# A change to a kernel

A Trainium2 kernel in raw Bass. Each change is traced through the code before it is run; then its result is given, and at the end why.

## The inputs

From the reference program:

~~~python
kernel_name = 'mk_adaln_ffn_d2_seqx_r4_790d44'
~~~

The reference program's inputs, by name, type and shape:

~~~text
x: float32 [4, 512, 512]
fside_BxSxS_0: float32 [4, 512, 512]
cond_512: float32 [4, 128]
L0_cond_w: float32 [512]
L0_cond_u: float32 [512]
L0_ffn_router_scale: float32 [512]
L0_ffn_gate_w: float32 [512, 8]
L0_ffn_gate_up: float32 [8, 512, 1024]
L0_ffn_down: float32 [8, 512, 512]
L0_ffn_per_expert_scale: float32 [8]
L1_cond_w: float32 [512]
L1_cond_u: float32 [512]
L1_ffn_Wg: float32 [512, 8]
L1_ffn_w1: float32 [8, 512, 2048]
L1_ffn_w2: float32 [8, 2048, 512]
~~~

## The kernel

This version passes the check below. Parts that the changes do not touch are left out, as marked.

~~~python
from contextlib import ExitStack
import numpy as np
import concourse.bass as bass
from concourse import mybir
F32 = mybir.dt.float32
F32R = mybir.dt.float32r
BF16 = mybir.dt.bfloat16
I32 = mybir.dt.int32
U32 = mybir.dt.uint32
ALU = mybir.AluOpType
ACT = mybir.ActivationFunctionType
AX = mybir.AxisListType
P = 128
B, T, D = 4, 512, 512
S = B * T
NT = S // P
KD = D // P
TB = T // P
E = 8
NQ = B * KD
# ... lines 21 to 26 left out
HROWS = S + P
# ... lines 28 to 32 left out
NTX = CAP // P
# ... lines 34 to 37 left out
NZ = 3
XRD = 2
E30 = float(np.exp(np.float64(30.0)))
CLIP = 30.0
assert NG * P == ROWS and 2 * S // P + E - 1 <= NG
ROUTE_A, ROUTE_B = NT // 2 + 2, NT // 2 + 5
ROUTE = ((0, 0, NT), (1, 0, NT // 2), (1, NT // 2, NT))
def static_wait(eng, sem, value):
# ... lines 46 to 52 stand in the diff
            return ctx.enter_context(nc.sbuf_tensor(name, shape, dt))
        def sem(name):
            return ctx.enter_context(nc.semaphore(name))
        hbuf = [nc.dram_tensor(f"hbuf{l}", (HROWS, D), F32, kind="Internal").ap() for l in range(2)]
# ... lines 57 to 59 left out
        ident = sb("ident", [P, P], F32)
# ... lines 61 to 83 left out
        gate = [par[:, 5 * KD + l * KD * E:5 * KD + (l + 1) * KD * E].rearrange("p (k e) -> p k e", k=KD)
                for l in range(2)]
        gate0s = sb("gate0s", [P, KD, E], F32)
        tsum = sb("tsum", [P, B], F32)
        tf = sb("tf", [P, B], F32)
        half = sb("half", [P, B], F32)
        gsc = sb("gsc", [P, B], F32)
        ew = sb("ew", [P, 2, KD], F32)
        dcy = sb("dcy", [P, 2, KD], F32)
        ssq = sb("ssq", [P, NT], F32)
        rms = sb("rms", [P, NT], F32)
        rstd = sb("rstd", [P, NT], F32)
        lgs = sb("lgs", [P, NT, E], F32)
# ... lines 97 to 113 left out
        first = sb("first", [P, 1], F32)
# ... lines 115 to 128 left out
        def at(kb, name, shape, dt):
            nbytes = int(np.prod(shape[1:])) * (2 if dt == BF16 else 4)
            off = int(kb * 1024)
# ... lines 132 to 149 stand in the diff
            return w[:, bass.ds(n, 1), :, :].rearrange("p o k f -> p (o k) f")
        wplace = cmp_m[:, :, :].rearrange("p e j -> p (e j)")[:, 0:NTAB].bitcast(I32)
        xr = [at(96 + 2 * i, f"xr{i}", [P, D], F32) for i in range(XRD)]
# ... lines 153 to 181 left out
        def w2c(w, p):
            return w[p][:, KD * HC:].rearrange("p (s d) -> p s d", s=2)
        bank = [ctx.enter_context(nc.psum_tensor(f"bank{i}", [P, 512], F32)) for i in range(8)]
# ... lines 185 to 190 stand in the diff
        GP, UP, TX, TA, YD, TRD = bank[0], bank[1], bank[2], bank[3], bank[4], bank[5]
        HB, TXF = [bank[5], bank[6]], bank[7]
        TXS = [bank[7], bank[6]]
# ... lines 194 to 200 stand in the diff
        s_hs = [sem(f"h_stored{i}") for i in range(2)]
        s_tab, s_more = sem("tile_tables"), sem("row_counts")
        s_oh, s_idxp, s_idx = sem("slot_one_hots"), sem("slot_tokens_summed"), sem("slot_tokens")
        s_wv, s_wtp, s_wt = sem("weight_terms"), sem("slot_weights_summed"), sem("slot_weights")
        s_const = sem("pool_constants")
        s_vset = sem("vector_setup_steps")
        s_aset = sem("scalar_setup_steps")
        s_sig = sem("sigmoid_x")
        s_kin = [sem(f"k_in{i}") for i in range(2)]
        s_e1, s_e20, s_e21 = sem("exp_k"), sem("exp_k_u0"), sem("exp_k_u1")
        s_eko = [sem(f"ek_stored{i}") for i in range(2)]
# ... lines 212 to 222 stand in the diff
        s_ms, s_rms = sem("mean_square"), sem("rms")
        s_vr = sem("vector_routing_steps")
        s_ex = sem("router_exp")
# ... lines 226 to 239 left out
        c_ekv, c_nf, c_nb, c_df, c_db = (sem("D_" + n) for n in ("ekv", "nf", "nb", "df", "db"))
        c_dd, c_dv, c_s1, c_s2, c_den = (sem("D_" + n) for n in ("dd", "dv", "s1", "s2", "den"))
        c_num, c_rat, c_tr, c_rt, c_out = (sem("D_" + n) for n in ("num", "rat", "tr", "rt", "ratio_stored"))
# ... lines 243 to 253 left out
        end_c = [sem(f"routing_ended{l}") for l in range(2)]
        end_d = sem("layer0_ended")
        end_f = sem("layer1_ended")
        def stage_ended(eng, s, of=5):
            eng.drain().then_inc(s, 1)
            eng.wait_ge(s, of)
        block = ctx.enter_context(nc.Block())
        @block.sync
# ... lines 262 to 320 stand in the diff
                static_wait(sp, d_lgu, t - 1)
                sp.dma_start(rgu[p][:, :, :].rearrange("p k f -> p (k f)"),
                             gu[bass.ds(e, 1)].rearrange("o p f -> (o p) f"), cond=c,
                             bounds_check="skip_entire_dma").then_inc(d_rgu[p], 16)
            def load_dn(t, p):
                e = sp.value_load(eidi[0:1, bass.ds(t, 1)], min_val=0, max_val=E - 1)
                c = sp.value_load(chgi[0:1, bass.ds(t, 1)], min_val=0, max_val=1)
                static_wait(sp, d_ldn, t - 1)
# ... lines 329 to 393 left out
        def _(pl):
# ... lines 395 to 398 left out
            g.memset(ones[:, :], 1.0).then_inc(s_const, 1)
            g.memset(one8[:, :], 1.0).then_inc(s_const, 1)
            g.memset(tick[:, :], 0.0).then_inc(s_const, 1)
            g.iota(iota_i[:, :], [[1, P]], base=0, channel_multiplier=0).then_inc(s_const, 1)
            g.iota(part_i[:, :], [[0, 1]], base=0, channel_multiplier=1).then_inc(s_const, 1)
            pl.wait_ge(s_const, 7)
            g.affine_select(out=ident[:, :], in_=ident[:, :], compare_op=ALU.not_equal, fill=1.0, base=0,
                            pattern=[[-1, P]], channel_multiplier=1).then_inc(s_const, 1)
            g.affine_select(out=tri[:, :], in_=tri[:, :], compare_op=ALU.is_gt, fill=0.0, base=0,
                            pattern=[[1, P]], channel_multiplier=-1).then_inc(s_const, 1)
            g.tensor_copy(iota_t[:, :], iota_i[:, 0:NTAB]).then_inc(s_const, 1)
            g.tensor_copy(iota_c[:, :], iota_i[:, :]).then_inc(s_const, 1)
            g.tensor_copy(part[:, :], part_i[:, :]).then_inc(s_const, 1)
            pl.wait_ge(s_const, 12)
            g.tensor_copy(iota_e[:, :], iota_t[:, 0:E]).then_inc(s_const, 1)
            g.tensor_scalar(iota_m[:, :], iota_t[:, 0:NT], float(P), None, ALU.mult).then_inc(s_const, 1)
            g.tensor_scalar(padrow[:, :], part[:, :], float(S), None, ALU.add).then_inc(s_const, 1)
            for k in range(2):
                g.tensor_scalar(jrel[:, k * NT:(k + 1) * NT], iota_t[:, 0:NT], float(-NT), None, ALU.add)\
# ... lines 418 to 451 stand in the diff
                if t >= XRD:
                    pl.wait_ge(d_tx, t - XRD + 1)
                g.indirect_dma_start(xr[n][:, :], None, hbuf[0][:, :],
                                     bass.IndirectOffsetOnAxis(idx[0][:, t:t + 1], 0),
                                     bounds_check=HROWS - 1, oob_is_err=False).then_inc(d_xr[n], 16)
            def scatter_d(t):
                pl.wait_ge(d_ye, t + 1)
                if t >= 1:
                    pl.wait_ge(d_yo, 16 * t)
                g.indirect_dma_start(out[:, :], bass.IndirectOffsetOnAxis(idx[0][:, t:t + 1], 0), yb[t % 2][:, :], None,
                                     bounds_check=HROWS - 1, oob_is_err=True, compute_op=ALU.add).then_inc(d_yo, 16)
            for t in range(XRD + 1):
                gather_d(t)
            pl.wait_ge(s_xo, 16 * B)
            def lo_dn(t, p):
                c = pl.value_load(chgi[0:1, bass.ds(t, 1)], min_val=0, max_val=1)
                pl.wait_ge(d_hdn, t + 1)
                static_wait(pl, d_ldn, t)
# ... lines 470 to 483 left out
                    g.tensor_tensor(cD["e21"][:, :], cD["dd"][:, :], cD["kT"][:, :], ALU.mult).then_inc(c_dv, 1)
# ... lines 485 to 490 left out
                    g.tensor_tensor(cD["nf"][:, :], cD["nf"][:, :], cD["nb"][:, :], ALU.add).then_inc(c_s1, 1)
                    pl.wait_ge(c_db, i + 1)
                    g.tensor_tensor(cD["df"][:, :], cD["df"][:, :], cD["db"][:, :], ALU.add).then_inc(c_s2, 1)
                    pl.wait_ge(c_s2, i + 1)
                    g.tensor_tensor(cD["dd"][:, :], cD["df"][:, :], cD["dd"][:, :], ALU.add).then_inc(c_den, 1)
# ... lines 496 to 546 left out
                scatter_f(E - 1, j)
            pl.wait_ge(f_yo, 16 * NG)
            stage_ended(pl, end_f)
        @block.scalar
        def _(act):
            s = nc.scalar
            act.wait_ge(s_vset, 1)
            s.activation(tf[:, :], tsum[:, :], ACT.Sigmoid).then_inc(s_aset, 1)
            act.wait_ge(s_par, 32)
            for l in range(2):
# ... lines 557 to 616 stand in the diff
                c = act.value_load(chgi[0:1, bass.ds(t, 1)], min_val=0, max_val=1)
                act.wait_ge(d_rgu[p], 16 * n_in)
                static_wait(act, d_gu, t - 1)
                static_wait(act, d_hgu, t)
# ... lines 621 to 624 left out
                s.activation(tick[0:1, 2:3], tick[0:1, 0:1], ACT.Copy).then_inc(d_hgu, 1)
            def hi_dn(t, p, n_in):
                c = act.value_load(chgi[0:1, bass.ds(t, 1)], min_val=0, max_val=1)
                act.wait_ge(d_rdn[p], 16 * n_in)
                static_wait(act, d_dn, t - 1)
                static_wait(act, d_hdn, t)
# ... lines 631 to 634 left out
                s.activation(tick[0:1, 4:5], tick[0:1, 0:1], ACT.Copy).then_inc(d_hdn, 1)
# ... lines 636 to 648 left out
            def stage_d(i, first, turn, nxt=True):
                for p in range(2):
# ... lines 651 to 660 left out
                    if p == 0 and turn:
                        act.wait_ge(c_tr, i - 1)
                        s.activation(rtb[:, :, :], quad(TRD), ACT.Copy).then_inc(c_rt, 1)
# ... lines 664 to 676 left out
            for j in range(NT):
                act.wait_ge(e_x[j % 8], 16 * (j // 8 + 1))
                if j >= 2:
# ... lines 680 to 689 stand in the diff
            hi_w(w1c, f_wh1, 0, 0, 1)
            stage_ended(act, end_c[1])
            softmax(2)
            hi_w(w2c, f_wh2, 0, 0, 1)
            def hi_xg(st, par_next, cols, txb):
                act.wait_ge(f_tx, st + 1)
                s.activation(XTh[:, par_next, :, cols], quad(txb), ACT.Copy).then_inc(f_xh, 1)
            def hi_h(f, p):
                act.wait_ge(f_h, f + 1)
                for h, (c, n) in enumerate(PART):
                    if h == 1:
                        static_wait(act, f_hl, 2 * f)
# ... lines 702 to 707 left out
            for G in range(NGRP):
# ... lines 709 to 726 left out
                if g == 3:
                    act.wait_ge(f_y, 4 * G + 4)
                    static_wait(act, f_yo, 16 * NTX * e)
                    for j in range(NTX):
                        s.activation(yo[j][:, :], bank[j][:, :], ACT.Copy,
                                     scale=wts[1][:, NTX * e + j:NTX * e + j + 1]).then_inc(f_ye, 1)
            stage_ended(act, end_f)
        @block.tensor
        def _(pe):
            m = nc.tensor
            def turn_rows(bank_, rows, np_=P, width=P):
# ... lines 738 to 766 stand in the diff
                m.matmul(RK[:, j0 * E:j1 * E], tri[:, :], msk[:, j0:j1, :].rearrange("p j e -> p (j e)"),
                         start=True, stop=False, skip_group_check=True)
                for j in range(j1 - 1):
# ... lines 770 to 777 left out
            def slot_tokens(n):
                l, j0, j1 = ROUTE[n]
                for k in range(2):
                    pe.wait_ge(s_oh, 2 * n + k + 1)
                    for j in range(j0, j1):
                        last = m.matmul(IDXB[l], ohlo[l][:, k, j, :],
                                        idxv[l][:, k, j, :, :].rearrange("p n g -> p (n g)"),
                                        start=(j0 == 0 and k == 0 and j == 0), stop=(j1 == NT and k == 1 and j == NT - 1),
                                        skip_group_check=True)
                if j1 == NT:
                    last.then_inc(s_idxp, 1)
            def slot_weights(n):
                l, j0, j1 = ROUTE[n]
                for k in range(2):
                    pe.wait_ge(s_wv, 2 * n + k + 1)
                    for j in range(j0, j1):
                        last = m.matmul(WTSB[l], ohlo[l][:, k, j, :],
                                        wtsv[l][:, k, j, :, :].rearrange("p n g -> p (n g)"),
                                        start=(j0 == 0 and k == 0 and j == 0), stop=(j1 == NT and k == 1 and j == NT - 1),
                                        skip_group_check=True)
# ... lines 798 to 838 left out
            def stage_d(i, first, turn, nxt=True):
# ... lines 840 to 847 left out
                if turn:
                    pe.wait_ge(c_rat, i - 1)
                    turn_rows(TRD, lambda j: cD["rat"][:, j * P:(j + 1) * P]).then_inc(c_tr, 1)
# ... lines 851 to 860 left out
            stage_d(NQ + 3, False, False, False)
            down(NG - 1, 1, *row_tile(NG - 1))
            stage_ended(pe, end_d)
# ... lines 864 to 872 stand in the diff
            slot_weights(1)
            stage_ended(pe, end_c[1])
            ranks(2)
            slot_tokens(2)
            slot_weights(2)
            def turn_xg(st, n, n_in, txb, before):
                pe.wait_ge(f_xg[n], 16 * n_in)
                static_wait(pe, f_xl, before)
                turn_rows(txb, lambda k: xg[n][:, k * P:(k + 1) * P]).then_inc(f_tx, 1)
            def hidden1(f, sub, wp, xp, four, five, not_four):
# ... lines 883 to 889 left out
                with pe.If(five):
                    static_wait(pe, f_hl, 2 * f)
# ... lines 892 to 897 left out
            def y_part(f, sub, wp, hp, zeroed, four, five, not_four):
# ... lines 899 to 901 left out
                def rows(j, c):
# ... lines 903 to 950 left out
                    stage_f(e, g, False, now, after)
                stage_f(e, 3, True, now, after)
            stage_ended(pe, end_f)
        @block.vector
        def _(dve):
            v = nc.vector
            dve.wait_ge(s_par, 32)
            v.tensor_reduce(tsum[:, :], rowp[:, 0:B * P].rearrange("p (b t) -> p b t", b=B), AX.X, ALU.add)\
             .then_inc(s_vset, 1)
            dve.wait_ge(s_aset, 1)
            v.tensor_scalar(half[:, :], tf[:, :], 0.5, 0.5, ALU.mult, ALU.add).then_inc(s_vset, 1)
# ... lines 962 to 967 stand in the diff
                     .then_inc(s_vset, 1)
# ... lines 969 to 1040 stand in the diff
                ins.then_inc(s_vr, 1)
                dve.wait_ge(s_vr, steps[0])
            def over_e(a):
                return a.unsqueeze(2).to_broadcast([P, a.shape[1], E])
# ... lines 1045 to 1058 stand in the diff
                v.tensor_tensor(lgs[:, js, :], lgs[:, js, :], over_e(mx[:, js]), ALU.subtract).then_inc(s_lx, 1)
                dve.wait_ge(s_ex, n + 1)
                link(v.tensor_reduce(sm[:, js], ex[:, js, :], AX.X, ALU.add))
# ... lines 1062 to 1074 left out
                v.tensor_tensor(msk[:, js, :], oh[:, 0, js, :], oh[:, 1, js, :], ALU.add).then_inc(s_mk, 1)
            def place(n):
                l, j0, j1 = ROUTE[n]
# ... lines 1078 to 1131 left out
            def one_hots(n):
                l, j0, j1 = ROUTE[n]
# ... lines 1134 to 1157 left out
            def weight_parts(n):
                l, j0, j1 = ROUTE[n]
# ... lines 1160 to 1181 left out
            def weight_terms(n):
                l, j0, j1 = ROUTE[n]
# ... lines 1184 to 1189 left out
            def weights_of_slots(l):
                dve.wait_ge(s_wtp, l + 1)
                link(v.tensor_copy(wts[l][:, :], WTSB[l][:, 0:NG]))
                link(v.tensor_tensor(wts[l][:, :], wts[l][:, :], WTSB[l][:, NG:2 * NG], ALU.add))
                v.tensor_tensor(wts[l][:, :], wts[l][:, :], WTSB[l][:, 2 * NG:3 * NG], ALU.add).then_inc(s_wt, 1)
            stage_ended(dve, end_c[0])
# ... lines 1196 to 1201 stand in the diff
            def lo_gu(t, p, half):
                c = dve.value_load(chgi[0:1, bass.ds(t, 1)], min_val=0, max_val=1)
                ks = slice(half * KD // 2, (half + 1) * KD // 2)
                if half == 0:
                    dve.wait_ge(d_hgu, t + 1)
                static_wait(dve, d_lgu, t)
# ... lines 1208 to 1220 left out
                v.tensor_tensor(cD["df"][:, :], cD["ek"][:, :], cD["kT"][:, :], ALU.mult).then_inc(c_ekv, 1)
                static_wait(dve, c_dm, q)
                v.scalar_tensor_tensor(cD["dd"][:, :], cD["e21"][:, :], E30, cD["ek"][:, :],
                                       ALU.min, ALU.subtract).then_inc(c_dd, 1)
# ... lines 1225 to 1248 left out
                v.scalar_tensor_tensor(cD["rat"][:, :], cD["num"][:, :], -1.0, cD["inv"][:, :],
                                       ALU.mult, ALU.mult).then_inc(c_rat, 1)
# ... lines 1251 to 1324 left out
            for G in range(NGRP):
# ... lines 1326 to 1335 left out
                if g == 3 and e + 1 < E:
                    for j in range(NTX):
                        dve.wait_ge(f_ye, NTX * e + j + 1)
                        v.memset(bank[j][:, :], 0.0).then_inc(f_yz, 1)
            stage_ended(dve, end_f)
def kernel(x, fside_BxSxS_0, cond_512, L0_cond_w, L0_cond_u, L0_ffn_router_scale, L0_ffn_gate_w,
# ... lines 1342 to 1349 left out
    def blocks(a, k):
        a = np.asarray(a)
        return a.reshape(a.shape[0], k, P, a.shape[2]).transpose(0, 2, 1, 3).reshape(a.shape[0], P, -1)
    w1 = np.asarray(L1_ffn_w1).reshape(E, KD, P, NC1, HC).transpose(0, 3, 2, 1, 4).reshape(E * NC1, P, KD * HC)
# ... lines 1354 to 1359 stand in the diff
        "rowpar": np.concatenate([np.asarray(cond_512).reshape(-1), np.asarray(L0_ffn_per_expert_scale)]),
        "gu": blocks(L0_ffn_gate_up, KD),
        "dn": blocks(L0_ffn_down, KD),
# ... lines 1363 to 1372 left out
~~~

## The check

Each version is built for the chip and then run in the instruction-level simulator with its race detector on. The run must end, and the outputs must be finite and agree with the reference within bounds. A version can fail by a data race, a semaphore race, a deadlock, NaN or inf, wrong values, a read of memory that it has not written, or a refusal by the build. The simulator fills memory that was never written with NaN and refuses most reads of bytes that still belong to an earlier tile. The race detector takes semaphore waits and drains, with what follows from them, as order. Queue order serves between TensorE's matmuls and transposes, except in the row-tile case below; on another engine it does not order a compute instruction's write after an earlier compute instruction's read, whatever the distance. It also counts as data races, when nothing orders them, two engines on one PSUM bank and 32-partition quadrant, reads included; two matmuls from different row tiles of one tiling mode into one bank and quadrant; and two Pool instructions in which different Q7 cores both read or both write the same 16 partitions, the cores being counted from each operand's start partition. A wait on an engine's compute instruction covers its earlier compute instructions. Most reads of SBUF or PSUM bytes last written under another tensor's name are refused, padding included.

## Change 1, to the kernel above

~~~diff
--- before.py
+++ after.py
@@ -46,7 +46,7 @@
     if isinstance(value, int) and value <= 0:
         return
     eng.wait_ge(sem, value)
-def adaln_moe_kernel(nc, x, fs_t, params, rowpar, gu, dn, wc, out):
+def adaln_moe_kernel(nc, x, x_t, fs_t, params, rowpar, gu, dn, wc, out):
     ctx = ExitStack()
     with ctx:
         def sb(name, shape, dt):
@@ -132,18 +132,20 @@
             assert arena0 + off + nbytes <= nc.sbuf_usable_end, (name, off + nbytes, nc.sbuf_usable_end - arena0)
             return nc.alloc_sbuf_tensor_at(name, shape, dt, offset=arena0 + off)
         h_rows = at(0, "h_rows", [P, NT, D], F32)
-        x_rows = at(32, "x_rows", [P, NT, D], F32)
+        sgT = at(32, "sgT", [P, NQ, T], F32)
         zero = at(64, "zero", [P, D], F32)
         iota_i = at(66, "iota_i", [P, P], I32)
         cmp_t = at(68, "cmp_t", [P, NTAB, E], F32)
         a_at = 72
         cA = {}
-        for n, deep in (("kT", 2), ("e1", 2), ("e20", 2), ("e21", 2), ("ek", 2), ("ekv", 2), ("nb", 2), ("db", 2),
-                        ("dv", 2), ("rat", 2), ("nf", 4), ("df", 4), ("dd", 4), ("r0", 4)):
+        for n, deep in (("kT", 4), ("e1", 2), ("e20", 4), ("e21", 2), ("ek", 2), ("ekv", 2), ("e2k", 4), ("nf", 2),
+                        ("nb", 2), ("df", 2), ("db", 2), ("dm", 2), ("r0", 2), ("t", 2), ("hT", 4)):
             cA[n] = at(a_at, "A_" + n, [P, deep, T], F32)
             a_at += 2 * deep
-        hT = [at(a_at, "hT0", [P, 2, KD, P], F32), at(104, "hT1", [P, 2, KD, P], F32)]
-        sqj = at(a_at + 4, "sqj", [P, D], F32)
+        diag = at(a_at, "diag", [P, NQ, P], F32)
+        hT1 = at(104, "hT1", [P, 2, KD, P], F32)
+        sqj = at(a_at + 8, "sqj", [P, D], F32)
+        dec0 = at(a_at + 10, "dec0", [P, B, KD], F32)
         wgu = at(0, "wgu", [P, 4, KD, 2 * F0], F32R)
         wdn = at(64, "wdn", [P, 4, KD, D], F32R)
         def place_of(w, n):
@@ -185,6 +187,7 @@
         dec = bank[7][:, 0:2 * B * KD].rearrange("p (l b c) -> p l b c", l=2, b=B)
         TR = [bank[0], bank[1]]
         HTB = [bank[2], bank[3]]
+        NUM, DEN = [bank[2], bank[3]], [bank[5], bank[6]]
         LGS, RK, TOT = [bank[4], bank[4], bank[7]], bank[5], bank[6]
         IDXB = [bank[6][:, 128:128 + 2 * NG], bank[0][:, 0:2 * NG]]
         WTSB = [bank[6][:, 256:256 + 3 * NG], bank[1][:, 0:3 * NG]]
@@ -194,7 +197,7 @@
         def quad(bk):
             return bk[:, :].rearrange("p (k f) -> p k f", k=4)
         s_par = sem("params_in")
-        s_x = sem("x_in")
+        s_x = [sem(f"x_in{b}") for b in range(B)]
         s_zero = sem("zero_made")
         s_zout = sem("zero_filled")
         s_xo = sem("x_to_out")
@@ -212,11 +215,11 @@
         s_euo = [sem(f"eu_stored{i}") for i in range(2)]
         s_ek, s_ekv = sem("ek_clipped"), sem("ekv_made")
         s_nf, s_nb, s_df, s_db = sem("num_forward"), sem("num_backward"), sem("den_forward"), sem("den_backward")
-        s_dd, s_dv = sem("bonus_den"), sem("bonus_num")
-        s_s1, s_s2, s_den = sem("num_sum"), sem("den_sum"), sem("den_made")
+        s_e2c, s_e2k = sem("bonus_clipped"), sem("bonus_num")
+        s_diag, s_dp, s_np = sem("decay_diagonal"), sem("den_summed"), sem("num_summed")
         s_dm, s_ln, s_r0, s_t, s_a = (sem(n) for n in ("den_bounded", "den_ln", "inverse", "den_inverse", "num_inverse"))
         c_dm, c_inv = sem("D_den_bounded"), sem("D_inverse")
-        s_num, s_rat, s_tr = sem("num_made"), sem("ratio_made"), sem("ratio_turned")
+        s_rat, s_hT, s_tr = sem("ratio_made"), sem("h_made"), sem("h_turned0")
         s_h = sem("h_part")
         s_ht, s_hte, s_lg = sem("h_turned"), sem("h_turned_copied"), sem("logits")
         s_sq = sem("h_squared")
@@ -262,59 +265,54 @@
         def _(sp):
             sp.dma_start(par[:, :], params).then_inc(s_par, 16)
             sp.dma_start(rowp[:, :], rowpar.partition_broadcast(P)).then_inc(s_par, 16)
-            def load_k(b, ct):
-                p, q = ct % 2, b * KD + ct
-                static_wait(sp, s_dv, q - 1)
-                static_wait(sp, s_e21, q - 1)
-                sp.dma_start(cA["kT"][:, p, :], fs_t[q]).then_inc(s_kin[p], 16)
-            def store_e(b, ct):
-                p, q = ct % 2, b * KD + ct
+            def load_k(q):
+                static_wait(sp, s_e2k, q - 3)
+                static_wait(sp, s_e21, q - 3)
+                sp.dma_start(cA["kT"][:, q % 4, :], fs_t[q]).then_inc(s_kin[q % 2], 16)
+            def store_e(q):
+                p = q % 2
                 sp.wait_ge(s_ek, q + 1)
                 sp.dma_start(ek_d[q], cA["ek"][:, p, :]).then_inc(s_eko[p], 16)
                 sp.wait_ge(s_e21, q + 1)
                 sp.dma_start(eu_d[q], cA["e21"][:, p, :]).then_inc(s_euo[p], 16)
             def load_x(b):
-                sp.dma_start(x_rows[:, b * TB:(b + 1) * TB, :], x[b * TB:(b + 1) * TB].rearrange("j p d -> p j d"))\
-                  .then_inc(s_x, 16)
-            load_k(0, 0)
-            load_k(0, 1)
-            load_x(0)
-            store_e(0, 0)
-            load_k(0, 2)
-            load_x(1)
-            store_e(0, 1)
-            load_k(0, 3)
-            load_x(2)
-            load_x(3)
-            sp.wait_ge(s_zero, 1)
-            for l in range(2):
-                sp.dma_start(hbuf[l][S:HROWS, :], zero[:, :]).then_inc(s_zout, 16)
-            sp.dma_start(out[S:HROWS, :], zero[:, :]).then_inc(s_zout, 16)
+                sp.dma_start(sgT[:, b * KD:(b + 1) * KD, :], x_t[b * KD:(b + 1) * KD].rearrange("q p t -> p q t"))\
+                  .then_inc(s_x[b], 16)
             def copy_x(b):
-                sp.dma_start(out[bass.ds(b * T, T), :], x[bass.ds(b * TB, TB)].rearrange("j p d -> (j p) d"))\
+                sp.dma_start(out[b * T:(b + 1) * T, :], x[b * TB:(b + 1) * TB].rearrange("j p d -> (j p) d"))\
                   .then_inc(s_xo, 16)
             def store_h(b):
                 sp.wait_ge(s_h, (b + 1) * KD)
-                sp.dma_start(hbuf[0][bass.ds(b * T, T), :].rearrange("(j p) d -> p j d", p=P),
-                             h_rows[:, bass.ds(b * TB, TB), :]).then_inc(s_hs[0], 16)
-            def stage_a(b):
-                for ct in range(KD):
-                    load_k(b, ct)
-                    store_e(b if ct >= 2 else b - 1, (ct + 2) % KD)
-                copy_x(b - 1)
-                store_h(b - 1)
-            with sp.Fori(1, B) as b:
-                stage_a(b)
-            store_e(B - 1, 2)
-            store_e(B - 1, 3)
-            copy_x(B - 1)
+                sp.dma_start(hbuf[0][b * T:(b + 1) * T, :].rearrange("(j p) d -> p j d", p=P),
+                             h_rows[:, b * TB:(b + 1) * TB, :]).then_inc(s_hs[0], 16)
+            load_k(0)
+            load_k(1)
+            load_x(0)
+            load_k(2)
+            load_x(1)
+            load_k(3)
+            for q in range(NQ):
+                b, ct = divmod(q, KD)
+                store_e(q)
+                if q + 4 < NQ:
+                    load_k(q + 4)
+                if q < 2:
+                    load_x(q + 2)
+                if q == 2:
+                    sp.wait_ge(s_zero, 1)
+                    for l in range(2):
+                        sp.dma_start(hbuf[l][S:HROWS, :], zero[:, :]).then_inc(s_zout, 16)
+                    sp.dma_start(out[S:HROWS, :], zero[:, :]).then_inc(s_zout, 16)
+                if ct == 3:
+                    copy_x(b)
+                    if b >= 1:
+                        store_h(b - 1)
             store_h(B - 1)
+            stage_ended(sp, end_c[0])
             for p in range(2):
                 sp.wait_ge(s_eko[p], 16 * NQ // 2)
                 sp.wait_ge(s_euo[p], 16 * NQ // 2)
-            sp.wait_ge(s_zout, 16 * NZ)
             sp.wait_ge(s_hs[0], 16 * B)
-            stage_ended(sp, end_c[0])
             def load_gu(t, p):
                 e = sp.value_load(eidi[0:1, bass.ds(t, 1)], min_val=0, max_val=E - 1)
                 c = sp.value_load(chgi[0:1, bass.ds(t, 1)], min_val=0, max_val=1)
@@ -418,34 +416,35 @@
                  .then_inc(s_const, 1)
             def carry_wait(c):
                 g.tensor_tensor(tick[0:1, c:c + 1], tick[0:1, 0:1], tick[0:1, 0:1], ALU.add)
-            def inverse_check(q, n):
+            def bonus(q):
+                p = q % 2
+                pl.wait_ge(s_e1, q + 1)
+                static_wait(pl, s_db, q - 1)
+                static_wait(pl, s_eko[p], 16 * (q // 2))
+                g.tensor_scalar(cA["ek"][:, p, :], cA["e1"][:, p, :], E30, None, ALU.min).then_inc(s_ek, 1)
+                static_wait(pl, s_nb, q - 1)
+                pl.wait_ge(s_ek, q + 1)
+                g.tensor_tensor(cA["ekv"][:, p, :], cA["ek"][:, p, :], cA["kT"][:, q % 4, :], ALU.mult)\
+                 .then_inc(s_ekv, 1)
+                pl.wait_ge(s_e20, q + 1)
+                g.tensor_scalar(cA["e20"][:, q % 4, :], cA["e20"][:, q % 4, :], E30, None, ALU.min).then_inc(s_e2c, 1)
+                static_wait(pl, s_np, q - 3)
+                pl.wait_ge(s_e2c, q + 1)
+                g.tensor_tensor(cA["e2k"][:, q % 4, :], cA["e20"][:, q % 4, :], cA["kT"][:, q % 4, :], ALU.mult)\
+                 .then_inc(s_e2k, 1)
+            def inverse_check(q):
                 pl.wait_ge(s_r0, q + 1)
-                g.tensor_tensor(cA["df"][:, n, :], cA["dd"][:, n, :], cA["r0"][:, n, :], ALU.mult).then_inc(s_t, 1)
-            def stage_a(b, first):
-                for ct in range(KD):
-                    p, q = ct % 2, b * KD + ct
-                    pl.wait_ge(s_dd, q + 1)
-                    static_wait(pl, s_num, q - 1)
-                    g.tensor_tensor(cA["dv"][:, p, :], cA["dd"][:, ct, :], cA["kT"][:, p, :], ALU.mult)\
-                     .then_inc(s_dv, 1)
-                    if not (first and ct < 2):
-                        inverse_check(q - 2, (ct + 2) % 4)
-                    pl.wait_ge(s_nb, q + 1)
-                    g.tensor_tensor(cA["nf"][:, ct, :], cA["nf"][:, ct, :], cA["nb"][:, p, :], ALU.add)\
-                     .then_inc(s_s1, 1)
-                    pl.wait_ge(s_db, q + 1)
-                    g.tensor_tensor(cA["df"][:, ct, :], cA["df"][:, ct, :], cA["db"][:, p, :], ALU.add)\
-                     .then_inc(s_s2, 1)
-                    pl.wait_ge(s_s2, q + 1)
-                    g.tensor_tensor(cA["dd"][:, ct, :], cA["df"][:, ct, :], cA["dd"][:, ct, :], ALU.add)\
-                     .then_inc(s_den, 1)
-            stage_a(0, True)
-            with pl.Fori(1, B) as b:
-                stage_a(b, False)
-            inverse_check(NQ - 2, 2)
-            inverse_check(NQ - 1, 3)
+                static_wait(pl, s_rat, q - 1)
+                g.tensor_tensor(cA["t"][:, q % 2, :], cA["dm"][:, q % 2, :], cA["r0"][:, q % 2, :], ALU.mult)\
+                 .then_inc(s_t, 1)
+            for q in range(NQ + 3):
+                if q >= 3:
+                    inverse_check(q - 3)
+                if q < NQ:
+                    bonus(q)
             stage_ended(pl, end_c[0])
             pl.wait_ge(s_tab, 5)
+            pl.wait_ge(s_zout, 16 * NZ)
             pl.wait_ge(s_idx, 1)
             def gather_d(t):
                 n = t % XRD
@@ -557,60 +556,75 @@
                 s.activation(ew[:, l, :], w_col[l], ACT.Exp).then_inc(s_aset, 1)
             act.wait_ge(s_aset, 3)
             s.activation(dcy[:, :, :], ew[:, :, :], ACT.Exp, scale=-1.0).then_inc(s_aset, 1)
-            def route_tile(l, j, n):
-                p = n % 2
-                act.wait_ge(s_ht, NT * l + j + 1)
-                s.activation(hT[l][:, p, :, :], quad(HTB[p]), ACT.Copy).then_inc(s_hte, 1)
-                if l == 0:
-                    static_wait(act, s_sq, j)
-                    s.activation(sqj[:, :], h_rows[:, j, :], ACT.Square, accum_out=ssq[:, bass.ds(j, 1)])\
-                     .then_inc(s_sq, 1)
-            def exps(b, ct):
-                p, q = ct % 2, b * KD + ct
-                act.wait_ge(s_kin[p], 16 * (2 * b + ct // 2 + 1))
-                static_wait(act, s_ekv, q - 1)
-                s.activation(cA["e1"][:, p, :], cA["kT"][:, p, :], ACT.Exp).then_inc(s_e1, 1)
-                static_wait(act, s_dd, q - 1)
-                s.activation(cA["e20"][:, p, :], cA["kT"][:, p, :], ACT.Exp,
+            def route_tile(j):
+                act.wait_ge(s_ht, j + 1)
+                s.activation(hT1[:, j % 2, :, :], quad(HTB[j % 2]), ACT.Copy).then_inc(s_hte, 1)
+            def exps(q):
+                p, ct = q % 2, q % KD
+                act.wait_ge(s_kin[p], 16 * (q // 2 + 1))
+                static_wait(act, s_ek, q - 1)
+                s.activation(cA["e1"][:, p, :], cA["kT"][:, q % 4, :], ACT.Exp).then_inc(s_e1, 1)
+                static_wait(act, s_dp, q - 3)
+                static_wait(act, s_e2k, q - 3)
+                s.activation(cA["e20"][:, q % 4, :], cA["kT"][:, q % 4, :], ACT.Exp,
                              bias=u_col[0][:, ct:ct + 1]).then_inc(s_e20, 1)
-                static_wait(act, s_euo[p], 16 * (2 * b + ct // 2))
-                s.activation(cA["e21"][:, p, :], cA["kT"][:, p, :], ACT.Exp,
+                static_wait(act, s_euo[p], 16 * (q // 2))
+                s.activation(cA["e21"][:, p, :], cA["kT"][:, q % 4, :], ACT.Exp,
                              bias=u_col[1][:, ct:ct + 1]).then_inc(s_e21, 1)
-            def first_inverse(q, n):
+            def diagonal(q):
+                b, ct = divmod(q, KD)
+                s.activation(diag[:, q, :], ident[:, :], ACT.Copy, scale=dec0[:, b, ct:ct + 1]).then_inc(s_diag, 1)
+            def sigmoid_x(b):
+                act.wait_ge(s_x[b], 16)
+                s.activation(sgT[:, b * KD:(b + 1) * KD, :], sgT[:, b * KD:(b + 1) * KD, :], ACT.Sigmoid)\
+                 .then_inc(s_sig, 1)
+            def first_inverse(q):
                 act.wait_ge(s_dm, q + 1)
-                s.activation(cA["r0"][:, n, :], cA["dd"][:, n, :], ACT.Ln).then_inc(s_ln, 1)
+                static_wait(act, s_t, q - 1)
+                static_wait(act, s_a, q - 1)
+                s.activation(cA["r0"][:, q % 2, :], cA["dm"][:, q % 2, :], ACT.Ln).then_inc(s_ln, 1)
                 act.wait_ge(s_ln, q + 1)
-                s.activation(cA["r0"][:, n, :], cA["r0"][:, n, :], ACT.Exp, scale=-1.0).then_inc(s_r0, 1)
-            def stage_a(b):
-                s.preload_act_table_set("natural_log_exp_and_others")
-                for ct in range(KD):
-                    q = b * KD + ct
-                    exps(b, ct)
-                    if not isinstance(b, int) or q >= 2:
-                        first_inverse(q - 2, (ct + 2) % 4)
-                    if not isinstance(b, int) or q >= 7:
-                        route_tile(0, q - 7, (ct + 1) % 2)
-                    if isinstance(b, int) and q == 3:
-                        act.wait_ge(s_x, 16 * B)
-                        for c in range(4):
-                            s.activation(x_rows[:, 4 * c:4 * c + 4, :], x_rows[:, 4 * c:4 * c + 4, :], ACT.Sigmoid)\
-                             .then_inc(s_sig, 1)
-            stage_a(0)
-            stage_a(1)
-            with act.Fori(2, B) as b:
-                stage_a(b)
+                s.activation(cA["r0"][:, q % 2, :], cA["r0"][:, q % 2, :], ACT.Exp, scale=-1.0).then_inc(s_r0, 1)
+            def h_part(q):
+                b, ct = divmod(q, KD)
+                act.wait_ge(s_tr, q + 1)
+                s.activation(h_rows[:, b * TB:(b + 1) * TB, ct * P:(ct + 1) * P], quad(TR[q % 2]), ACT.Copy)\
+                 .then_inc(s_h, 1)
+            def square(j):
+                act.wait_ge(s_h, j // TB * KD + KD)
+                static_wait(act, s_sq, j)
+                s.activation(sqj[:, :], h_rows[:, j, :], ACT.Square, accum_out=ssq[:, j:j + 1]).then_inc(s_sq, 1)
             s.preload_act_table_set("natural_log_exp_and_others")
-            first_inverse(NQ - 2, 2)
-            first_inverse(NQ - 1, 3)
-            for j in range(NQ - 7, NT):
-                route_tile(0, j, j)
+            exps(0)
+            exps(1)
+            act.wait_ge(s_const, 8)
+            act.wait_ge(s_vset, 16)
+            for n in range(NQ + 3):
+                if n + 2 < NQ:
+                    exps(n + 2)
+                if n < NQ:
+                    diagonal(n)
+                if n in (1, 5):
+                    for b in range(n // 2, n // 2 + 2):
+                        sigmoid_x(b)
+                    s.preload_act_table_set("natural_log_exp_and_others")
+                if 1 <= n <= NQ:
+                    first_inverse(n - 1)
+                if n >= 3:
+                    h_part(n - 3)
+                if n >= 7:
+                    square(n - 7)
+            for j in range(NQ - 4, NT):
+                square(j)
             def softmax(n):
                 l, j0, j1 = ROUTE[n]
                 act.wait_ge(s_lx, n + 1)
                 s.activation(ex[:, j0:j1, :], lgs[:, j0:j1, :], ACT.Exp).then_inc(s_ex, 1)
             stage_ended(act, end_c[0])
             act.wait_ge(s_ms, 1)
-            s.activation(rms[:, :], rstd[:, :], ACT.Sqrt).then_inc(s_rms, 1)
+            s.activation(rms[:, :], rstd[:, :], ACT.Ln).then_inc(s_rms, 1)
+            act.wait_ge(s_rms, 1)
+            s.activation(rms[:, :], rms[:, :], ACT.Exp, scale=-0.5).then_inc(s_rms, 1)
             softmax(0)
             act.wait_ge(s_tab, 5)
             def hi_gu(t, p, n_in):
@@ -680,10 +694,10 @@
                     act.wait_ge(e_h, j - 1)
                 s.activation(sgx[j % 2][:, :], xin[j % 8][:, :], ACT.Sigmoid).then_inc(e_sg, 1)
                 if j >= 1:
-                    route_tile(1, j - 1, j - 1)
+                    route_tile(j - 1)
                 if j == ROUTE_A:
                     softmax(1)
-            route_tile(1, NT - 1, NT - 1)
+            route_tile(NT - 1)
             def hi_w(half_of, wh_sem, c, p, n_in):
                 act.wait_ge(f_w[p], 16 * n_in)
                 s.activation(half_of(wch, p), half_of(wrw, p), ACT.Copy).then_inc(wh_sem, 1)
@@ -738,29 +752,49 @@
                 for k in range(KD):
                     last = m.transpose(bank_[:, k * width:(k + 1) * width], rows(k), ident[0:np_, 0:np_])
                 return last
-            def turn_h(l, j):
-                static_wait(pe, s_hte, NT * l + j - 1)
+            def turn_h(j):
+                static_wait(pe, s_hte, j - 1)
                 turn_rows(HTB[j % 2], lambda k: h_rows[:, j, k * P:(k + 1) * P]).then_inc(s_ht, 1)
-            def logits(l, j):
-                pe.wait_ge(s_hte, NT * l + j + 1)
-                w = gate0s if l == 0 else gate[1]
-                LG = LGS[0 if l == 0 else 1 if j < NT // 2 else 2]
+            def logits(j):
+                pe.wait_ge(s_hte, j + 1)
+                LG = LGS[1 if j < NT // 2 else 2]
                 for k in range(KD):
-                    last = m.matmul(LG[:, j * E:(j + 1) * E], hT[l][:, j % 2, k, :], w[:, k, :],
+                    last = m.matmul(LG[:, j * E:(j + 1) * E], hT1[:, j % 2, k, :], gate[1][:, k, :],
                                     start=(k == 0), stop=(k == KD - 1))
                 last.then_inc(s_lg, 1)
             pe.wait_ge(s_const, 17)
-            pe.wait_ge(s_vset, 15)
-            for q in range(NQ + 8):
-                if 7 <= q < NT + 7:
-                    pe.wait_ge(s_h, (q - 7) // TB * KD + KD)
-                    turn_h(0, q - 7)
-                if 2 <= q < NQ + 2:
-                    pe.wait_ge(s_rat, q - 1)
-                    static_wait(pe, s_h, q - 3)
-                    turn_rows(TR[q % 2], lambda j: cA["rat"][:, q % 2, j * P:(j + 1) * P]).then_inc(s_tr, 1)
-                if q >= 8:
-                    logits(0, q - 8)
+            pe.wait_ge(s_vset, 16)
+            def sums(q):
+                p = q % 2
+                for sum_, own, s_own, fwd, s_fwd, bwd, s_bwd, s_free, s_sum in (
+                        (DEN[p], "e20", s_e2c, "df", s_df, "db", s_db, s_dm, s_dp),
+                        (NUM[p], "e2k", s_e2k, "nf", s_nf, "nb", s_nb, s_hT, s_np)):
+                    static_wait(pe, s_free, q - 1)
+                    pe.wait_ge(s_own, q + 1)
+                    m.matmul(sum_[:, :], ident[:, :], cA[own][:, q % 4, :], start=True, stop=False,
+                             skip_group_check=True)
+                    pe.wait_ge(s_fwd, q + 1)
+                    m.matmul(sum_[:, :], ident[:, :], cA[fwd][:, p, :], start=False, stop=False,
+                             skip_group_check=True)
+                    pe.wait_ge(s_diag, q + 1)
+                    pe.wait_ge(s_bwd, q + 1)
+                    m.matmul(sum_[:, 0:T - 1], diag[:, q, :], cA[bwd][:, p, 1:T], start=False, stop=True,
+                             skip_group_check=True).then_inc(s_sum, 1)
+            def logits_and_rows(q):
+                b, ct = divmod(q, KD)
+                pe.wait_ge(s_hT, q + 1)
+                for j in range(TB):
+                    n = b * TB + j
+                    last = m.matmul(LGS[0][:, n * E:(n + 1) * E], cA["hT"][:, q % 4, j * P:(j + 1) * P],
+                                    gate0s[:, ct, :], start=(ct == 0), stop=(ct == KD - 1), skip_group_check=True)
+                last.then_inc(s_lg, 1)
+                static_wait(pe, s_h, q - 1)
+                turn_rows(TR[q % 2], lambda j: cA["hT"][:, q % 4, j * P:(j + 1) * P]).then_inc(s_tr, 1)
+            for q in range(NQ + 3):
+                if q >= 3:
+                    logits_and_rows(q - 3)
+                if q < NQ:
+                    sums(q)
             def ranks(n):
                 l, j0, j1 = ROUTE[n]
                 pe.wait_ge(s_mk, n + 1)
@@ -864,9 +898,9 @@
             for j in range(NT + 1):
                 if j < NT:
                     pe.wait_ge(e_h, j + 1)
-                    turn_h(1, j)
+                    turn_h(j)
                 if j >= 1:
-                    logits(1, j - 1)
+                    logits(j - 1)
                 if j == ROUTE_B - 2:
                     ranks(1)
             slot_tokens(1)
@@ -962,6 +996,8 @@
             v.tensor_scalar(gsc[:, :], tf[:, :], -0.2, -0.8, ALU.mult, ALU.add).then_inc(s_vset, 1)
             dve.wait_ge(s_aset, 4)
             dve.wait_ge(s_vset, 3)
+            v.tensor_tensor(dec0[:, :, :], dcy[:, 0, :].unsqueeze(1).to_broadcast([P, B, KD]),
+                            half[:, :].unsqueeze(2).to_broadcast([P, B, KD]), ALU.mult).then_inc(s_vset, 1)
             for l in range(2):
                 for b in range(B):
                     v.tensor_scalar(dec[:, l, b, :], dcy[:, l, :], half[:, b:b + 1], None, ALU.mult)\
@@ -969,72 +1005,58 @@
             for k in range(KD):
                 v.tensor_scalar(gate0s[:, k, :], gate[0][:, k, :], rs_col[:, k:k + 1], float(D) ** -0.5,
                                 ALU.mult, ALU.mult).then_inc(s_vset, 1)
-            dve.wait_ge(s_vset, 15)
+            dve.wait_ge(s_vset, 16)
             def scan(dst, src, d, reverse):
                 st = slice(None, None, -1) if reverse else slice(None)
                 return v.tensor_tensor_scan(dst[:, st], d.to_broadcast([P, T]), src[:, st], 0.0,
                                             ALU.mult, ALU.add)
-            def scans(b, ct):
-                p, q = ct % 2, b * KD + ct
-                d = dec[:, 0, :, :].rearrange("p b c -> p (b c)")[:, bass.ds(q, 1)]
-                dve.wait_ge(s_e1, q + 1)
-                static_wait(dve, s_eko[p], 16 * (2 * b + ct // 2))
-                v.tensor_scalar(cA["ek"][:, p, :], cA["e1"][:, p, :], E30, None, ALU.min).then_inc(s_ek, 1)
-                v.scalar_tensor_tensor(cA["ekv"][:, p, :], cA["e1"][:, p, :], E30, cA["kT"][:, p, :],
-                                       ALU.min, ALU.mult).then_inc(s_ekv, 1)
+            def num_scan(q, way, reverse, done):
+                dve.wait_ge(s_ekv, q + 1)
+                static_wait(dve, s_np, q - 1)
+                b, ct = divmod(q, KD)
+                scan(cA[way][:, q % 2, :], cA["ekv"][:, q % 2, :], dec[:, 0, b, ct:ct + 1], reverse).then_inc(done, 1)
+            def den_scan(q, way, reverse, done):
                 dve.wait_ge(s_ek, q + 1)
-                dve.wait_ge(s_e20, q + 1)
-                v.scalar_tensor_tensor(cA["dd"][:, ct, :], cA["e20"][:, p, :], E30, cA["ek"][:, p, :],
-                                       ALU.min, ALU.subtract).then_inc(s_dd, 1)
-                dve.wait_ge(s_ekv, q + 1)
-                scan(cA["nf"][:, ct, :], cA["ekv"][:, p, :], d, False).then_inc(s_nf, 1)
-                scan(cA["nb"][:, p, :], cA["ekv"][:, p, :], d, True).then_inc(s_nb, 1)
-                scan(cA["df"][:, ct, :], cA["ek"][:, p, :], d, False).then_inc(s_df, 1)
-                scan(cA["db"][:, p, :], cA["ek"][:, p, :], d, True).then_inc(s_db, 1)
-            def num_den(q, ct):
-                dve.wait_ge(s_s1, q + 1)
-                v.tensor_tensor(cA["nf"][:, ct, :], cA["nf"][:, ct, :], cA["dv"][:, ct % 2, :], ALU.add)\
-                 .then_inc(s_num, 1)
-                dve.wait_ge(s_den, q + 1)
-                v.tensor_scalar(cA["dd"][:, ct, :], cA["dd"][:, ct, :], 1e-8, None, ALU.max).then_inc(s_dm, 1)
-            def ratio(q, ct):
+                static_wait(dve, s_dp, q - 1)
+                b, ct = divmod(q, KD)
+                scan(cA[way][:, q % 2, :], cA["ek"][:, q % 2, :], dec[:, 0, b, ct:ct + 1], reverse).then_inc(done, 1)
+            def bound_a(q):
+                dve.wait_ge(s_dp, q + 1)
+                static_wait(dve, s_ln, q - 1)
+                static_wait(dve, s_t, q - 1)
+                v.tensor_scalar(cA["dm"][:, q % 2, :], DEN[q % 2][:, :], 1e-8, None, ALU.max).then_inc(s_dm, 1)
+            def num_inverse(q):
+                dve.wait_ge(s_np, q + 1)
                 dve.wait_ge(s_r0, q + 1)
-                dve.wait_ge(s_num, q + 1)
-                v.tensor_tensor(cA["nf"][:, ct, :], cA["nf"][:, ct, :], cA["r0"][:, ct, :], ALU.mult).then_inc(s_a, 1)
+                v.tensor_tensor(NUM[q % 2][:, :], NUM[q % 2][:, :], cA["r0"][:, q % 2, :], ALU.mult).then_inc(s_a, 1)
+            def ratio_a(q):
                 dve.wait_ge(s_a, q + 1)
                 dve.wait_ge(s_t, q + 1)
-                v.scalar_tensor_tensor(cA["rat"][:, ct % 2, :], cA["df"][:, ct, :], 2.0, cA["nf"][:, ct, :],
+                v.scalar_tensor_tensor(NUM[q % 2][:, :], cA["t"][:, q % 2, :], 2.0, NUM[q % 2][:, :],
                                        ALU.subtract, ALU.mult).then_inc(s_rat, 1)
-            def h_part(b, ct):
-                q = b * KD + ct
-                dve.wait_ge(s_tr, q + 1)
-                rows = bass.ds(b * TB, TB)
-                v.scalar_tensor_tensor(h_rows[:, rows, ct * P:(ct + 1) * P], x_rows[:, rows, ct * P:(ct + 1) * P],
-                                       gsc[:, bass.ds(b, 1)], quad(TR[ct % 2]), ALU.mult, ALU.mult)\
-                 .then_inc(s_h, 1)
-            def stage_a(b, first):
-                for ct in range(KD):
-                    q = b * KD + ct
-                    scans(b, ct)
-                    if not (first and ct < 1):
-                        num_den(q - 1, (ct + 3) % 4)
-                    if not (first and ct < 2):
-                        ratio(q - 2, (ct + 2) % 4)
-                    if ct >= 3:
-                        if first:
-                            dve.wait_ge(s_sig, 4)
-                        h_part(b, ct - 3)
-                    elif not first:
-                        h_part(b - 1, ct + 1)
-            stage_a(0, True)
-            with dve.Fori(1, B) as b:
-                stage_a(b, False)
-            num_den(NQ - 1, 3)
-            ratio(NQ - 2, 2)
-            h_part(B - 1, 1)
-            ratio(NQ - 1, 3)
-            h_part(B - 1, 2)
-            h_part(B - 1, 3)
+            def h_made(q):
+                dve.wait_ge(s_rat, q + 1)
+                dve.wait_ge(s_sig, q // KD + 1)
+                static_wait(dve, s_tr, q - 3)
+                v.scalar_tensor_tensor(cA["hT"][:, q % 4, :], NUM[q % 2][:, :], gsc[:, q // KD:q // KD + 1],
+                                       sgT[:, q, :], ALU.mult, ALU.mult).then_inc(s_hT, 1)
+            for n in range(NQ + 2):
+                if n < NQ:
+                    num_scan(n, "nf", False, s_nf)
+                if n >= 2:
+                    num_inverse(n - 2)
+                if n < NQ:
+                    num_scan(n, "nb", True, s_nb)
+                if 1 <= n <= NQ:
+                    bound_a(n - 1)
+                if n < NQ:
+                    den_scan(n, "df", False, s_df)
+                if n >= 2:
+                    ratio_a(n - 2)
+                if n < NQ:
+                    den_scan(n, "db", True, s_db)
+                if n >= 2:
+                    h_made(n - 2)
             steps = [0]
             def link(ins):
                 steps[0] += 1
@@ -1045,14 +1067,13 @@
             def choose(n):
                 l, j0, j1 = ROUTE[n]
                 js, nj = slice(j0, j1), j1 - j0
-                dve.wait_ge(s_lg, NT * l + j1)
+                dve.wait_ge(s_lg, NQ if l == 0 else NQ + j1)
                 lg = LGS[n][:, j0 * E:j1 * E].rearrange("p (j e) -> p j e", e=E)
                 if l == 0:
                     dve.wait_ge(s_sq, NT)
                     v.tensor_scalar(rstd[:, :], ssq[:, :], 1.0 / D, 1e-6, ALU.mult, ALU.add).then_inc(s_ms, 1)
-                    dve.wait_ge(s_rms, 1)
-                    link(v.reciprocal(rstd[:, :], rms[:, :]))
-                    link(v.tensor_tensor(lgs[:, :, :], lg, over_e(rstd[:, :]), ALU.mult))
+                    dve.wait_ge(s_rms, 2)
+                    link(v.tensor_tensor(lgs[:, :, :], lg, over_e(rms[:, :]), ALU.mult))
                 else:
                     link(v.tensor_copy(lgs[:, js, :], lg))
                 link(v.tensor_reduce(mx[:, js], lgs[:, js, :], AX.X, ALU.max))
@@ -1196,6 +1217,7 @@
             choose(0)
             weight_parts(0)
             place(0)
+            dve.wait_ge(s_hs[0], 16 * B)
             one_hots(0)
             tokens_of_slots(0)
             weight_terms(0)
@@ -1354,6 +1376,7 @@
     w2 = blocks(np.asarray(L1_ffn_w2).reshape(E * NC1, HC, D), HC // P)
     arrays = {
         "x": np.asarray(x).reshape(NT, P, D),
+        "x_t": np.asarray(x).transpose(0, 2, 1).reshape(NQ, P, T),
         "fs_t": np.asarray(fside_BxSxS_0).transpose(0, 2, 1).reshape(NQ, P, T),
         "params": np.concatenate([cols(L0_cond_w), cols(L0_cond_u), cols(L1_cond_w), cols(L1_cond_u),
                                   cols(L0_ffn_router_scale), gates(L0_ffn_gate_w), gates(L1_ffn_Wg)], axis=1),
~~~

### Trace

1. The diff in order.
- The signature gains `x_t`.
- Arena: `x_rows` becomes `sgT` [P,16,512]. The `cA` set is redrawn (kT, e20, e2k, hT four deep, the rest two). `diag`, `hT1`, `sqj` and `dec0` are placed.
- PSUM: `NUM` = banks 2,3 and `DEN` = banks 5,6.
- Semaphores: `s_x` becomes four; s_e2c, s_e2k, s_diag, s_dp, s_np, s_hT come in; s_dd, s_dv, s_s1, s_s2, s_den, s_num go out.
- Sync: unrolled loads and stores, with kT loads four deep.
- Pool: `bonus` and `inverse_check`.
- Scalar: `exps`, `diagonal`, `sigmoid_x`, `h_part`, `square`; rms by Ln and Exp.
- Tensor: `sums` and `logits_and_rows`.
- Vector: `dec0`, scans, `bound_a`, `num_inverse`, `ratio_a`, `h_made`; `choose` without the reciprocal; a wait on `s_hs[0]`.
- Host: the array `x_t`.

2. Arena. The depths sum to 4+2+4+2+2+2+4+2+2+2+2+2+2+2+4 = 38, times 2 KiB is 76, so a_at = 148. `diag` is 16*128*4 = 8 KiB, to 156; `sqj` runs to 158; `dec0` adds 64 bytes. The old top was 150. The limit rests on `arena0`, which is not printed, so no total can be formed. `hT1` at 104 lies over `e2k` (104 to 112), but its writer `route_tile` runs in layer 1 after `end_c[0]`, and writes before `logits` reads. No overlap is live.

3. Setup counts. tsum, half, gsc = 3; dec0 makes 4; dec 8 makes 12; gate0s 4 makes 16. The waits `s_vset, 16` agree. `dec0` is in SBUF, so Scalar's `scale=dec0[...]` does not touch bank 7 beside Vector's reads of `dec`.

4. Does the algebra hold? The old sum was nf + nb + (e2-ek)k, with ek at t counted once net. The new one is e2k + nf(t) + d*nb(t+1), through `diag[:, q, :]` on `[p, 1:T]` into columns 0 to 510. As nb(t) = d*nb(t+1) + ek*k, the two agree, and column 511 rightly gets no backward term. Clipping precedes the identity products (`s_e2c`), so no 0*inf arises there.

5. PSUM reuse in `sums`. DEN[p] at q waits s_dm >= q-1, which is `bound_a(q-2)`, its only reader. NUM[p] waits s_hT >= q-1, which is `h_made(q-2)`, its last reader. TR[p] waits s_h >= q-1, which is `h_part(q-2)`. Each DEN and NUM bank holds one `start=True` group, so the clear harms no other group there. These close.

6. Ring waits. e1: `s_ek, q-1` covers the reader at q-2. e20 four deep: s_dp and s_e2k >= q-3 cover the readers at q-4. ek: s_db >= q-1 and the store's s_eko; s_df is earlier on Vector than s_db. ekv: s_nb >= q-1. hT: s_tr >= q-3, and the logits matmuls precede the transposes on Tensor. dm: s_ln and s_t >= q-1. These close for q=0, 7 and 15.

7. kT as memory. `load_k(q)` waits s_e2k and s_e21 >= q-3, so every reader of slot q-4 is done: e1 and e20 come before e21 on Scalar, ekv before e2k on Pool. The bytes are safe.

8. kT as a count. The buffer now has four slots, but the load still does `.then_inc(s_kin[q % 2], 16)`, and `s_kin` is still `for i in range(2)`. Can two loads on one semaphore be in flight at a partial wait? For q = 0 to 3 both static waits have values -3 to 0 and emit nothing. So Sync issues loads 0, 1, x0, 2, x1, 3 with no wait between. Loads 0 and 2 both add to s_kin[0]. `exps(0)` waits `16 * (0 // 2 + 1)` = 16, which load 2's increments can help to meet or meet alone. The Trainium skill's DMA page says two in-flight DMAs sharing a semaphore can fill the count early, and that completion is not FIFO per issuing engine. Nothing orders load 2 after that wait.

9. The middle trip. `load_k(q+4)` follows `store_e(q)` and needs s_e21 >= q+1, so only `exps(q)` is known done. Load q+4 and load q+2 share a parity, and the wait of `exps(q+2)` may be pending. At q=4, load 8 can be out while `exps(6)` waits for 64 on s_kin[0]. The old code made load 2 wait s_e21 >= 1, after `exps(0)` had passed its wait; that protection went with the two-deep ring. The condition holds on every pass, so a semaphore race stands, and a possible early read of kT behind it.

10. Other DMA counts. `s_x` is one semaphore per load. s_zout (48), s_xo and s_hs[0] (64) are waited on at their totals. s_eko[p]: the store at q waits s_ek >= q+1, and Pool made that ek only after waiting 16*(q//2). These close.

11. Logits. In `logits_and_rows` the loop is ct outside, j inside, with `start=(ct == 0)`. Can four open groups share bank 4? At b=0, ct=0, the matmul for n=1 has first_mm and clears the written bits of the whole 2 KiB bank in all quadrants, those of n=0 included. The Trainium skill's PSUM page says the next matmul without it then overwrites. After n=3 only columns 24 to 31 keep bits. At ct=1, n=0,1,2 overwrite, so their ct=0 part is lost. Three tiles of every four get wrong logits; `skip_group_check=True` silences the group check. A finite wrong value would follow at the end.

12. Remaining places. In `choose`, the NQ and NQ+j1 counts match 16 layer-0 increments plus one per layer-1 tile. s_rms reaches 2. `square(j)` waits s_h >= 4*(j//4)+4; at n=7, h_part(4) has issued, so no cycle. Scalar's first_inverse(n-1) needs bound_a(n-1), which needs sums(n-1) and e20(n-1), issued earlier. No deadlock shows.

13. Weighing. Two faults stand. The shared `s_kin` wait would be met in the first trip by the race detector, while the run is under way; the lost logits would show only when outputs are compared. The forecast is a semaphore race on `s_kin[0]`, with wrong values as the next likely result should same-queue loads be taken as ordered.

Verdict before the run: it fails with a semaphore race (chance of passing: 4 in 100).

### Result

The version failed with a semaphore race.

~~~text
SemaphoreRace: Activation (I-5580) waits for semaphore $122 k_in0 >= 16, which can be met by SP (I-157) (incremented it to 16) and also by SP (I-160) (incremented it to 32): on hardware the wait may pass after either.
~~~

## Trying a fix

Steps 8 and 9 found it: `$122 k_in0` is `s_kin[0]`, Activation's I-5580 is its wait for 16, and SP's I-157 and I-160, reaching 16 and 32, fit loads 0 and 2. The repair tried gives each kT slot its own semaphore; step 11's shared-bank clear is mended too.

~~~diff
--- before.py
+++ after.py
@@ -210,5 +210,5 @@
         s_aset = sem("scalar_setup_steps")
         s_sig = sem("sigmoid_x")
-        s_kin = [sem(f"k_in{i}") for i in range(2)]
+        s_kin = [sem(f"k_in{i}") for i in range(4)]
         s_e1, s_e20, s_e21 = sem("exp_k"), sem("exp_k_u0"), sem("exp_k_u1")
         s_eko = [sem(f"ek_stored{i}") for i in range(2)]
@@ -269,5 +269,5 @@
                 static_wait(sp, s_e2k, q - 3)
                 static_wait(sp, s_e21, q - 3)
-                sp.dma_start(cA["kT"][:, q % 4, :], fs_t[q]).then_inc(s_kin[q % 2], 16)
+                sp.dma_start(cA["kT"][:, q % 4, :], fs_t[q]).then_inc(s_kin[q % 4], 16)
             def store_e(q):
                 p = q % 2
@@ -562,5 +562,5 @@
             def exps(q):
                 p, ct = q % 2, q % KD
-                act.wait_ge(s_kin[p], 16 * (q // 2 + 1))
+                act.wait_ge(s_kin[q % 4], 16 * (q // 4 + 1))
                 static_wait(act, s_ek, q - 1)
                 s.activation(cA["e1"][:, p, :], cA["kT"][:, q % 4, :], ACT.Exp).then_inc(s_e1, 1)
@@ -787,5 +787,6 @@
                     n = b * TB + j
                     last = m.matmul(LGS[0][:, n * E:(n + 1) * E], cA["hT"][:, q % 4, j * P:(j + 1) * P],
-                                    gate0s[:, ct, :], start=(ct == 0), stop=(ct == KD - 1), skip_group_check=True)
+                                    gate0s[:, ct, :], start=(q == 0 and j == 0), stop=(ct == KD - 1),
+                                    skip_group_check=True)
                 last.then_inc(s_lg, 1)
                 static_wait(pe, s_h, q - 1)
~~~

Load q+4 waits for `s_e21` of q, so it follows the wait of `exps(q)` on the shared semaphore; 16 * (q // 4 + 1) counts exactly its loads. In bank 4 one clear at q = 0, j = 0 leaves every later column to overwrite once, then add. Two more semaphores are needed. The main risk is the last `ek` stores, whose bytes at 96 to 100 KiB `xr` reuses after only the `s_hs[0]` wait. Chance of passing: 74 in 100.

The patched version passed the check.

The pass confirms that four semaphores with `16 * (q // 4 + 1)` cure the race, and that no later fault stops the check; it was not run on a chip. No order is added and the four-deep ring stays. The `start` hunk was not tested alone. The forecast's `ek` bytes are safe in the check: Vector waits `s_hs[0]` >= 64, and the last store counted there follows the last `ek` store on SP's queue. Within one ring a later packet's write comes after an earlier packet's read. Pool's first gather waits for `s_idx`, whose increment stands in left-out lines, so that link is not shown.

## Why change 1 failed

The message names the fault: two different increments can meet the wait. An increment that a wait did not count is safe when it is ordered after the wait, or after the increments that the wait counted. Load 2's increment was ordered after neither the wait of `exps(0)` nor load 0's increments. Before the change, load 2 waited `s_e21` >= 1, which comes after `exps(0)` has passed its own wait.

The Trainium skill's DMA page adds that two in-flight DMAs sharing a semaphore can fill the count before the earlier has landed. So a chip could be harmed too, reading stale kT (not run).

The trace in hindsight. Steps 8 and 9 decided it, and both hold. Step 2 left the arena total open on the unprinted `arena0`; the failing version was built and reached the race detector, so the `assert` on `nc.sbuf_usable_end` held.

Step 11's lost logits were not reached by the failing run, so the wrong values it foresees were not observed. By the Trainium skill's PSUM page the fault is real on a chip. The patched version does not have it: `start=(q == 0 and j == 0)` clears bank 4 once, and each tile's columns are then overwritten at ct=0 and added to afterwards.

To carry over. When a DMA ring is deepened, check that its completion semaphores grow with it: where a wait counts only the first load, the increments of a second load on that semaphore must be ordered after that wait, or after the first load's own increments.
